# A change to a kernel

A Trainium2 kernel in Tile for eight cores. Each change is traced through the code before it is run; then its result is given, and at the end why.

## The inputs

From the reference program:

~~~python
kernel_name = 'mk_adaln_ffn_d1_seqx_r4_7fd389'
~~~

The reference program's inputs, by name, type and shape, before any split over the cores:

~~~text
x: bfloat16 [16, 256, 512]
cond_2048: bfloat16 [16, 512]
L0_cond_Wq: bfloat16 [256, 256]
L0_cond_Wk: bfloat16 [256, 256]
L0_cond_Wv: bfloat16 [256, 256]
L0_cond_b: bfloat16 [1]
L0_ffn_w_gate_up: bfloat16 [4096, 512]
L0_ffn_w_proj: bfloat16 [512, 2048]
~~~

## The kernel

This version passes the check below.

~~~python
import concourse.tile as tile
import concourse.bass as bass
from concourse import mybir
from concourse.masks import make_identity
BF = mybir.dt.bfloat16
F32 = mybir.dt.float32
I32 = mybir.dt.int32
U16 = mybir.dt.uint16
AF = mybir.ActivationFunctionType
ALU = mybir.AluOpType
AX = mybir.AxisListType
GROUP = [list(range(8))]
EPS = 1.1920928955078125e-07
SAFE = 64.0
def input_shard_spec():
    c = ("core_a", "core_b", "hbm")
    return {
        "x": (c, None, None),
        "cond_2048": (c, None),
        "L0_ffn_w_gate_up": (c, None),
        "L0_ffn_w_proj": (None, c),
    }
def kernel(tc, ins, outs):
    nc = tc.nc
    out = outs[0]
    x, cond = ins["x"], ins["cond_2048"]
    with tc.sbuf_pool(name="cs", bufs=1) as cs, \
         tc.sbuf_pool(name="wk", bufs=2) as wk, \
         tc.psum_pool(name="ps3", bufs=1) as ps3, \
         tc.psum_pool(name="ps1", bufs=2) as ps1, \
         tc.psum_pool(name="psV", bufs=1) as psV, \
         tc.psum_pool(name="psG", bufs=2) as psG, \
         tc.manual_schedule():
        wqkv = cs.tile([128, 3, 2, 256], BF, name="wqkv")
        xt = cs.tile([128, 4, 512], BF, name="xt")
        wg = cs.tile([128, 3072], BF, name="wg")
        mrow = cs.tile([8, 128], BF, name="mrow")
        xr = x[:, :, :].rearrange("b (k p) t -> p b k t", p=128)
        def load_w(i, n):
            nc.sync.dma_start(out=wqkv[:, i], in_=ins[n][:, :].rearrange("(a p) c -> p a c", p=128))
        wsrc = ins["L0_ffn_w_gate_up"][:, :].rearrange("(a p) d -> p a d", p=128)
        wdst = wg[:, 0:2048].rearrange("p (a d) -> p a d", a=4)
        load_w(0, "L0_cond_Wq")
        load_w(1, "L0_cond_Wk")
        nc.sync.dma_start(out=xt[:, 0:2], in_=xr[:, 0])
        nc.sync.dma_start(out=wdst, in_=wsrc)
        load_w(2, "L0_cond_Wv")
        nc.sync.dma_start(out=mrow[:], in_=cond[:, :].rearrange("b (k p) -> (b k) p", p=128))
        nc.sync.dma_start(out=xt[:, 2:4], in_=xr[:, 1])
        nc.sync.dma_start(out=wg[:, 2048:3072].rearrange("p (a d) -> p a d", a=4),
                          in_=ins["L0_ffn_w_proj"][:, :].rearrange("(a p) d -> p a d", p=128))
        warm = cs.tile([128, 512], BF, name="warm")
        nc.vector.memset(warm[:], 0.0)
        one = cs.tile([128, 1], F32, name="one")
        nc.vector.memset(one[:], 1.0)
        ones_bf = cs.tile([128, 1], BF, name="ones_bf")
        nc.vector.memset(ones_bf[:], 1.0)
        mhalf = cs.tile([128, 1], F32, name="mhalf")
        nc.vector.memset(mhalf[:], -0.5)
        tdum = cs.tile([128, 1], F32, name="tdum")
        nc.scalar.activation(tdum[:], one[:], AF.Exp)
        ident = cs.tile([128, 128], BF, name="ident")
        make_identity(nc, ident[:])
        pidx = cs.tile([128, 1], I32, name="pidx")
        nc.gpsimd.iota(pidx[:], pattern=[[0, 1]], base=0, channel_multiplier=1)
        jidx = cs.tile([128, 128], I32, name="jidx")
        nc.gpsimd.iota(jidx[:], pattern=[[1, 128]], base=0, channel_multiplier=0)
        ph = cs.tile([128, 1], I32, name="ph")
        nc.vector.tensor_scalar(ph[:], pidx[:], 4, None, op0=ALU.arith_shift_right)
        par = cs.tile([128, 1], I32, name="par")
        nc.vector.tensor_scalar(par[:], ph[:], 1, None, op0=ALU.bitwise_and)
        jh = cs.tile([128, 128], I32, name="jh")
        nc.vector.tensor_scalar(jh[:], jidx[:], 4, None, op0=ALU.arith_shift_right)
        phf = cs.tile([128, 1], F32, name="phf")
        nc.vector.tensor_copy(phf[:], ph[:])
        eo = cs.tile([128, 2], F32, name="eo")
        nc.vector.tensor_scalar(eo[:, 0:1], par[:], 0, None, op0=ALU.is_equal)
        nc.vector.tensor_scalar(eo[:, 1:2], par[:], 1, None, op0=ALU.is_equal)
        bdiag = cs.tile([128, 128], F32, name="bdiag")
        nc.vector.tensor_scalar(bdiag[:], jh[:], phf[:, 0:1], None, op0=ALU.is_equal)
        wps = ps3.tile([128, 3, 512], F32, name="wps", tag="t3")
        for _ in range(7):
            nc.tensor.matmul(wps[:, 0], warm[:, 0:128], warm[:], start=True, stop=True)
        wT = cs.tile([128, 3, 2, 256], BF, name="wT")
        def wtrans(i):
            tp = psG.tile([128, 2, 256], BF, name="tp", tag="g")
            for cb in range(2):
                for ob in range(2):
                    nc.tensor.transpose(tp[:, cb, ob * 128:(ob + 1) * 128],
                                        wqkv[:, i, ob, cb * 128:(cb + 1) * 128], ident[:])
            if i == 0:
                nc.scalar.mul(wT[:, 0], tp[:], 0.25)
            else:
                nc.vector.tensor_copy(wT[:, i], tp[:])
        mcol = cs.tile([128, 8], F32, name="mcol")
        def mask_cols():
            mps = psV.tile([128, 8], BF, name="mps", tag="v")
            nc.tensor.transpose(mps[:], mrow[:], ident[0:8, 0:8])
            nc.vector.tensor_copy(mcol[:], mps[:])
        qs, ks, vs, yT = {}, {}, {}, {}
        def qkv(c, first=False):
            b, ob = divmod(c, 2)
            osl = slice(ob * 128, ob * 128 + 128)
            qp = psG.tile([128, 512], F32, name="qp", tag="g")
            for cb in range(2):
                nc.tensor.matmul(qp[:], wT[:, 0, cb, osl], xt[:, 2 * b + cb], start=cb == 0, stop=cb == 1)
            kp = psG.tile([128, 512], F32, name="kp", tag="g")
            for cb in range(2):
                nc.tensor.matmul(kp[:], wT[:, 1, cb, osl], xt[:, 2 * b + cb], start=cb == 0, stop=cb == 1)
            kt = cs.tile([128, 512], BF, name=f"kt{c}")
            qe = cs.tile([128, 2, 512], BF, name=f"qe{c}")
            qm = wk.tile([128, 1], F32, name="qm")
            km = wk.tile([128, 1], F32, name="km")
            qk = wk.tile([128, 1], F32, name="qk")
            g = wk.tile([128, 2], F32, name="g")
            nc.vector.tensor_reduce(out=qm[:], in_=qp[:], op=ALU.max, axis=AX.X, apply_absolute_value=True)
            nc.vector.tensor_reduce(out=km[:], in_=kp[:], op=ALU.max, axis=AX.X, apply_absolute_value=True)
            if first:
                nc.scalar.copy(kt[:], kp[:])
            else:
                nc.vector.tensor_copy(kt[:], kp[:])
            nc.vector.tensor_mul(qk[:], qm[:], km[:])
            bp = psV.tile([128, 1], F32, name="bp", tag="v")
            nc.tensor.matmul(bp[:], bdiag[:], qk[:], start=True, stop=True)
            nc.vector.scalar_tensor_tensor(g[:], bp[:].broadcast_to([128, 2]), SAFE, eo[:],
                                           op0=ALU.is_le, op1=ALU.mult)
            nc.vector.tensor_scalar(qe[:, 0], qp[:], g[:, 0:1], None, op0=ALU.mult)
            if first:
                nc.scalar.mul(qe[:, 1], qp[:], g[:, 1:2])
            else:
                nc.vector.tensor_scalar(qe[:, 1], qp[:], g[:, 1:2], None, op0=ALU.mult)
            qs[c], ks[c] = qe, kt
        def vproj(b, h):
            if h == 0:
                va = cs.tile([128, 4, 16, 17], BF, name=f"va{b}")
                vs[b] = va
                nc.gpsimd.tensor_copy(va[:, :, :, 16],
                                      mcol[:, 4 * b:4 * b + 4].unsqueeze(2).broadcast_to([128, 4, 16]))
            va = vs[b]
            vp = psG.tile([128, 2, 16, 16], F32, name="vp", tag="g")
            for j in range(2):
                tb = 2 * h + j
                for cb in range(2):
                    nc.tensor.matmul(vp[:, j].rearrange("p a d -> p (a d)"),
                                     xt[:, 2 * b + cb, tb * 128:(tb + 1) * 128], wT[:, 2, cb],
                                     start=cb == 0, stop=cb == 1)
            for j in range(2):
                tb = 2 * h + j
                nc.vector.tensor_scalar(va[:, tb, :, 0:16], vp[:, j], mcol[:, 4 * b + tb:4 * b + tb + 1], None,
                                        op0=ALU.mult)
        sc, pt = {}, {}
        def scores(k):
            c, pr, kb = k // 8, (k % 8) // 4, k % 4
            t3 = ps3.tile([128, 3, 512], F32, name="t3")
            t1 = ps1.tile([128, 512], F32, name="t1")
            for i in range(4):
                r = 32 * i
                nc.tensor.matmul(t3[:, i] if i < 3 else t1[:], ks[c][r:r + 32, kb * 128:(kb + 1) * 128],
                                 qs[c][r:r + 32, pr], start=True, stop=True)
            sc[k] = (t3, t1)
        def exp_a(k):
            p = wk.tile([128, 4, 512], BF, name="p", bufs=9)
            nc.scalar.activation(p[:, 0:3], sc[k][0][:], AF.Exp)
            pt[k] = p
        def exp_b(k):
            nc.scalar.activation(pt[k][:, 3], sc[k][1][:], AF.Exp)
        pvt = {}
        def pv_head(c, pr, i):
            b, ob = divmod(c, 2)
            if i == 0:
                pvt[c, pr] = psV.tile([128, 4, 4, 17], F32, name="pv", tag="v")
            pv = pvt[c, pr]
            k0 = 8 * c + 4 * pr
            for qb in range(4):
                for kb in range(4):
                    nc.tensor.matmul(pv[:, qb, i], pt[k0 + kb][:, i, qb * 128:(qb + 1) * 128],
                                     vs[b][:, kb, 8 * ob + 2 * i + pr], start=kb == 0, stop=kb == 3)
            if i == 3:
                if pr == 0:
                    yT[c] = cs.tile([128, 4, 128], BF, name=f"y{c}")
                y = yT[c]
                rc = wk.tile([128, 4, 4], F32, name="rc")
                nc.vector.reciprocal(rc[:], pv[:, :, :, 16])
                nc.vector.tensor_tensor(y[:].rearrange("p q (h e d) -> p q h e d", e=2, d=16)[:, :, :, pr],
                                        pv[:, :, :, 0:16], rc[:].unsqueeze(3).broadcast_to([128, 4, 4, 16]),
                                        op=ALU.mult)
        WG = cs.tile([128, 8, 4, 512], BF, name="WG")
        WP = cs.tile([128, 8, 2, 512], BF, name="WP")
        def ternary(lo, hi, tag):
            n = (hi - lo) // 64
            w3 = wg[:, lo:hi].rearrange("p (g e) -> p g e", e=64)
            wa = wk.tile([128, hi - lo], BF, name=f"wa{tag}", bufs=1)
            am = wk.tile([128, n], F32, name=f"am{tag}", bufs=1)
            sq = wk.tile([128, n], BF, name=f"sc{tag}", bufs=1)
            th = wk.tile([128, n], F32, name=f"th{tag}", bufs=1)
            big = wk.tile([128, hi - lo], BF, name=f"big{tag}", bufs=1)
            sg = wk.tile([128, hi - lo], BF, name=f"sg{tag}", bufs=1)
            nc.vector.tensor_scalar(wa[:].bitcast(U16), wg[:, lo:hi].bitcast(U16), 0x7FFF, None, op0=ALU.bitwise_and)
            yield
            nc.vector.tensor_reduce(out=am[:], in_=w3, op=ALU.add, axis=AX.X, apply_absolute_value=True)
            nc.vector.tensor_scalar(sq[:], am[:], 1.0 / 64.0, 1e-8, op0=ALU.mult, op1=ALU.max)
            nc.vector.tensor_scalar(th[:], sq[:], 0.501953125, None, op0=ALU.mult)
            yield
            nc.vector.tensor_tensor(big[:].rearrange("p (g e) -> p g e", e=64),
                                    wa[:].rearrange("p (g e) -> p g e", e=64),
                                    th[:].unsqueeze(2).broadcast_to([128, n, 64]), op=ALU.is_gt)
            yield
            nc.vector.scalar_tensor_tensor(sg[:].bitcast(U16).rearrange("p (g e) -> p g e", e=64),
                                           w3.bitcast(U16), 0x8000,
                                           sq[:].bitcast(U16).unsqueeze(2).broadcast_to([128, n, 64]),
                                           op0=ALU.bitwise_and, op1=ALU.bitwise_or)
            yield
            nc.vector.tensor_tensor(sg[:], sg[:], big[:], op=ALU.mult)
            yield sg
        def run(gen):
            r = None
            for r in gen:
                pass
            return r
        def send_gu(q):
            mine = cs.tile([128, 4, 512], BF, name="mine_gu")
            for kb2 in range(2):
                tp = psG.tile([128, 2, 512], BF, name="tpw", tag="g")
                for j in range(2):
                    kb = 2 * kb2 + j
                    for rb in range(4):
                        nc.tensor.transpose(tp[:, j, rb * 128:(rb + 1) * 128],
                                            q[:, rb * 512 + kb * 128:rb * 512 + kb * 128 + 128], ident[:])
                nc.vector.tensor_copy(mine[:, 2 * kb2:2 * kb2 + 2], tp[:])
            with tc.collective(replica_groups=GROUP, shared_outs=[WG[:]], sems=1) as cc:
                inc = cc.remote_dma_broadcast_einops(WG[:].rearrange("p r a f -> p r (a f)"),
                                                     mine[:].rearrange("p a f -> p (a f)"),
                                                     remote_sem=cc.sems[0], repeat="R p f -> S p R f")
                cc.wait_inc(cc.sems[0], inc, acquire=[WG[:]])
        def send_p(q):
            mine = cs.tile([128, 2, 512], BF, name="mine_p")
            tp = psG.tile([128, 2, 512], BF, name="tpw", tag="g")
            for hb in range(2):
                for db in range(4):
                    nc.tensor.transpose(tp[:, hb, db * 128:(db + 1) * 128],
                                        q[:, db * 256 + hb * 128:db * 256 + hb * 128 + 128], ident[:])
            nc.vector.tensor_copy(mine[:], tp[:])
            with tc.collective(replica_groups=GROUP, shared_outs=[WP[:]], sems=1) as cc:
                inc = cc.remote_dma_broadcast_einops(WP[:].rearrange("p r a f -> p r (a f)"),
                                                     mine[:].rearrange("p a f -> p (a f)"),
                                                     remote_sem=cc.sems[0], repeat="R p f -> S p R f")
                cc.wait_inc(cc.sems[0], inc, acquire=[WP[:]])
        hT, h2T, gut = {}, {}, {}
        def gu_mm(c, u, tail=False):
            if u == 0:
                hT[c] = wk.tile([128, 16, 128], BF, name="h")
                h2T[c] = wk.tile([128, 16, 128], BF, name="h2")
            if tail and u % 2:
                gt = ps1.tile([128, 512], F32, name="gu1", tag="t1")
            else:
                gt = psG.tile([128, 512], F32, name="gu", tag="g")
            gu = gt[:].rearrange("p (a f) -> p a f", a=4)
            for i in range(4):
                hb = 2 * u + (i % 2)
                r = hb // 4 + (4 if i >= 2 else 0)
                for kb in range(4):
                    nc.tensor.matmul(gu[:, i], WG[:, r, kb, (hb % 4) * 128:(hb % 4) * 128 + 128], yT[c][:, kb],
                                     start=kb == 0, stop=kb == 3)
            gut[c, u] = gu
        def gu_act(c, u):
            gu = gut[c, u]
            h, h2 = hT[c], h2T[c]
            th = wk.tile([128, 2, 128], BF, name="tanh", bufs=3)
            nc.scalar.activation(th[:], gu[:, 0:2], AF.Tanh, scale=0.5)
            sl = wk.tile([128, 2, 128], BF, name="sl", bufs=3)
            nc.vector.scalar_tensor_tensor(sl[:], th[:], 1.0, gu[:, 0:2], op0=ALU.add, op1=ALU.mult)
            nc.vector.tensor_tensor(h[:, 2 * u:2 * u + 2], sl[:], gu[:, 2:4], op=ALU.mult)
            nc.gpsimd.tensor_tensor(h2[:, 2 * u:2 * u + 2], h[:, 2 * u:2 * u + 2],
                                    h[:, 2 * u:2 * u + 2], op=ALU.mult)
        ppt, invt = {}, {}
        def sumsq(c, tail=False):
            ss = (psG if tail else psV).tile([128, 1], F32, name="ss", tag="g" if tail else "v")
            for hb in range(16):
                nc.tensor.matmul(ss[:], h2T[c][:, hb], ones_bf[:], start=hb == 0, stop=hb == 15)
            v = wk.tile([128, 1], F32, name="v")
            nc.vector.tensor_scalar(v[:], ss[:], 1.0 / 2048.0, 4.0 * EPS, op0=ALU.mult, op1=ALU.add)
            inv = wk.tile([128, 1], F32, name="inv")
            nc.gpsimd.tensor_tensor(inv[:], v[:], mhalf[:], op=ALU.pow)
            invt[c] = inv
        def proj(c, part):
            if part == 0:
                ppt[c] = psV.tile([128, 512], F32, name="pp", tag="v")
            for hb in range(4 * part, 4 * part + 4):
                nc.tensor.matmul(ppt[c][:], hT[c][:, hb], WP[:, hb // 2, hb % 2], start=hb == 0, stop=hb == 15)
        def finish(c):
            b, ob = divmod(c, 2)
            o = cs.tile([128, 512], BF, name=f"o{c}")
            nc.vector.scalar_tensor_tensor(o[:], ppt[c][:], invt[c][:, 0:1], xt[:, c], op0=ALU.mult, op1=ALU.add)
            every = cs.tile([128, 8, 512], BF, name=f"every{c}")
            with tc.collective(replica_groups=GROUP, shared_outs=[every[:]], sems=1) as cc:
                inc = cc.remote_dma_broadcast_einops(every[:], o[:], remote_sem=cc.sems[0],
                                                     repeat="R p f -> S p R f")
                cc.wait_inc(cc.sems[0], inc, acquire=[every[:]])
            dst = out[:, ob * 128:(ob + 1) * 128, :].rearrange("(r b) p t -> b p r t", b=2)
            nc.sync.dma_start(out=dst[b], in_=every[:])
        wtrans(0)
        wtrans(1)
        qkv(0, first=True)
        scores(0)
        wtrans(2)
        mask_cols()
        qgu = run(ternary(0, 2048, "gu"))
        fill = {k: [] for k in range(40)}
        def at(k, cost, fn, *a, **kw):
            fill[k].append((fn, a, kw))
        at(0, 0, vproj, 0, 0)
        at(0, 0, vproj, 0, 1)
        at(1, 0, qkv, 1)
        at(3, 0, send_gu, qgu)
        at(4, 0, lambda: send_p(run(ternary(2048, 3072, "p"))))
        at(5, 0, qkv, 2)
        at(6, 0, vproj, 1, 0)
        at(6, 0, vproj, 1, 1)
        at(7, 0, qkv, 3)
        for c in range(4):
            for pr in range(2):
                for i in range(4):
                    at(8 * c + 4 * pr + 4, 0, pv_head, c, pr, i)
        pend = {k: [] for k in range(48)}
        def gu_at(k, c, u):
            fill[k].append((gu_mm, (c, u), {}))
            pend[k + 1].append((c, u))
        tail = []
        gk = 10
        for c in range(3):
            gk = max(gk, 8 * (c + 1) + 1)
            for u in range(8):
                if gk < 32:
                    gu_at(gk, c, u)
                    gk += 1
                else:
                    tail.append((c, u))
            pk = gk + 1
            if pk + 3 < 32:
                base = pk if pk % 4 == 1 else pk + (1 - pk) % 4
                at(base, 0, sumsq, c)
                at(base, 0, proj, c, 0)
                at(base, 0, proj, c, 1)
                at(base + 1, 0, proj, c, 2)
                at(base + 1, 0, proj, c, 3)
                at(base + 1, 0, finish, c)
                last_done = c
        for k in range(32):
            exp_a(k)
            for cu in pend[k]:
                gu_act(*cu)
            exp_b(k)
            for fn, a, kw in fill[k]:
                fn(*a, **kw)
            if k < 31:
                scores(k + 1)
        for cu in pend[32]:
            gu_act(*cu)
        for fn, a, kw in fill[32]:
            fn(*a, **kw)
        for c, u in tail:
            gu_mm(c, u, tail=True)
            gu_act(c, u)
        for c in range(last_done + 1, 3):
            for p in range(4):
                proj(c, p)
            sumsq(c, tail=True)
            finish(c)
        for u in range(8):
            gu_mm(3, u, tail=True)
            gu_act(3, u)
        for p in range(4):
            proj(3, p)
        sumsq(3, tail=True)
        finish(3)
~~~

## The check

Each version is built for the chip and then run in the instruction-level simulator with its race detector on. The run must end, and the outputs must be finite and agree with the reference within bounds. A version can fail by a data race, a semaphore race, a deadlock, NaN or inf, wrong values, a read of memory that it has not written, or a refusal by the build. The simulator fills memory that was never written with NaN and refuses most reads of bytes that still belong to an earlier tile. Tile gives a tile its slot at its first write; tiles of one tag take their slots in the order in which the code first writes them, while other ready work may be reordered; a deadlock over slots is found when the kernel is built.

## Change 1, to the kernel above

~~~diff
--- before.py
+++ after.py
@@ -43,9 +43,10 @@
         load_w(0, "L0_cond_Wq")
         load_w(1, "L0_cond_Wk")
         nc.sync.dma_start(out=xt[:, 0:2], in_=xr[:, 0])
-        nc.sync.dma_start(out=wdst, in_=wsrc)
+        nc.sync.dma_start(out=wdst[:, 0:2], in_=wsrc[:, 0:2])
+        nc.sync.dma_start(out=mrow[:], in_=cond[:, :].rearrange("b (k p) -> (b k) p", p=128))
         load_w(2, "L0_cond_Wv")
-        nc.sync.dma_start(out=mrow[:], in_=cond[:, :].rearrange("b (k p) -> (b k) p", p=128))
+        nc.sync.dma_start(out=wdst[:, 2:4], in_=wsrc[:, 2:4])
         nc.sync.dma_start(out=xt[:, 2:4], in_=xr[:, 1])
         nc.sync.dma_start(out=wg[:, 2048:3072].rearrange("p (a d) -> p a d", a=4),
                           in_=ins["L0_ffn_w_proj"][:, :].rearrange("(a p) d -> p a d", p=128))
@@ -78,6 +79,10 @@
         nc.vector.tensor_scalar(eo[:, 1:2], par[:], 1, None, op0=ALU.is_equal)
         bdiag = cs.tile([128, 128], F32, name="bdiag")
         nc.vector.tensor_scalar(bdiag[:], jh[:], phf[:, 0:1], None, op0=ALU.is_equal)
+        b64 = cs.tile([128, 128], BF, name="b64")
+        nc.vector.memset(b64[:], 0.0)
+        nc.vector.memset(b64[0:64, 0:64], 1.0)
+        nc.vector.memset(b64[64:128, 64:128], 1.0)
         wps = ps3.tile([128, 3, 512], F32, name="wps", tag="t3")
         for _ in range(7):
             nc.tensor.matmul(wps[:, 0], warm[:, 0:128], warm[:], start=True, stop=True)
@@ -177,116 +182,101 @@
                                      vs[b][:, kb, 8 * ob + 2 * i + pr], start=kb == 0, stop=kb == 3)
             if i == 3:
                 if pr == 0:
-                    yT[c] = cs.tile([128, 4, 128], BF, name=f"y{c}")
+                    yT[c] = cs.tile([128, 4, 2, 64], BF, name=f"y{c}")
                 y = yT[c]
                 rc = wk.tile([128, 4, 4], F32, name="rc")
                 nc.vector.reciprocal(rc[:], pv[:, :, :, 16])
-                nc.vector.tensor_tensor(y[:].rearrange("p q (h e d) -> p q h e d", e=2, d=16)[:, :, :, pr],
+                nc.vector.tensor_tensor(y[:, :, pr].rearrange("p q (h d) -> p q h d", d=16),
                                         pv[:, :, :, 0:16], rc[:].unsqueeze(3).broadcast_to([128, 4, 4, 16]),
                                         op=ALU.mult)
-        WG = cs.tile([128, 8, 4, 512], BF, name="WG")
-        WP = cs.tile([128, 8, 2, 512], BF, name="WP")
-        def ternary(lo, hi, tag):
-            n = (hi - lo) // 64
-            w3 = wg[:, lo:hi].rearrange("p (g e) -> p g e", e=64)
-            wa = wk.tile([128, hi - lo], BF, name=f"wa{tag}", bufs=1)
-            am = wk.tile([128, n], F32, name=f"am{tag}", bufs=1)
-            sq = wk.tile([128, n], BF, name=f"sc{tag}", bufs=1)
-            th = wk.tile([128, n], F32, name=f"th{tag}", bufs=1)
-            big = wk.tile([128, hi - lo], BF, name=f"big{tag}", bufs=1)
-            sg = wk.tile([128, hi - lo], BF, name=f"sg{tag}", bufs=1)
-            nc.vector.tensor_scalar(wa[:].bitcast(U16), wg[:, lo:hi].bitcast(U16), 0x7FFF, None, op0=ALU.bitwise_and)
-            yield
-            nc.vector.tensor_reduce(out=am[:], in_=w3, op=ALU.add, axis=AX.X, apply_absolute_value=True)
-            nc.vector.tensor_scalar(sq[:], am[:], 1.0 / 64.0, 1e-8, op0=ALU.mult, op1=ALU.max)
-            nc.vector.tensor_scalar(th[:], sq[:], 0.501953125, None, op0=ALU.mult)
-            yield
-            nc.vector.tensor_tensor(big[:].rearrange("p (g e) -> p g e", e=64),
-                                    wa[:].rearrange("p (g e) -> p g e", e=64),
-                                    th[:].unsqueeze(2).broadcast_to([128, n, 64]), op=ALU.is_gt)
-            yield
-            nc.vector.scalar_tensor_tensor(sg[:].bitcast(U16).rearrange("p (g e) -> p g e", e=64),
-                                           w3.bitcast(U16), 0x8000,
-                                           sq[:].bitcast(U16).unsqueeze(2).broadcast_to([128, n, 64]),
-                                           op0=ALU.bitwise_and, op1=ALU.bitwise_or)
-            yield
-            nc.vector.tensor_tensor(sg[:], sg[:], big[:], op=ALU.mult)
-            yield sg
-        def run(gen):
-            r = None
-            for r in gen:
-                pass
-            return r
-        def send_gu(q):
-            mine = cs.tile([128, 4, 512], BF, name="mine_gu")
-            for kb2 in range(2):
-                tp = psG.tile([128, 2, 512], BF, name="tpw", tag="g")
-                for j in range(2):
-                    kb = 2 * kb2 + j
-                    for rb in range(4):
-                        nc.tensor.transpose(tp[:, j, rb * 128:(rb + 1) * 128],
-                                            q[:, rb * 512 + kb * 128:rb * 512 + kb * 128 + 128], ident[:])
-                nc.vector.tensor_copy(mine[:, 2 * kb2:2 * kb2 + 2], tp[:])
-            with tc.collective(replica_groups=GROUP, shared_outs=[WG[:]], sems=1) as cc:
-                inc = cc.remote_dma_broadcast_einops(WG[:].rearrange("p r a f -> p r (a f)"),
-                                                     mine[:].rearrange("p a f -> p (a f)"),
-                                                     remote_sem=cc.sems[0], repeat="R p f -> S p R f")
-                cc.wait_inc(cc.sems[0], inc, acquire=[WG[:]])
-        def send_p(q):
-            mine = cs.tile([128, 2, 512], BF, name="mine_p")
-            tp = psG.tile([128, 2, 512], BF, name="tpw", tag="g")
-            for hb in range(2):
-                for db in range(4):
-                    nc.tensor.transpose(tp[:, hb, db * 128:(db + 1) * 128],
-                                        q[:, db * 256 + hb * 128:db * 256 + hb * 128 + 128], ident[:])
-            nc.vector.tensor_copy(mine[:], tp[:])
-            with tc.collective(replica_groups=GROUP, shared_outs=[WP[:]], sems=1) as cc:
-                inc = cc.remote_dma_broadcast_einops(WP[:].rearrange("p r a f -> p r (a f)"),
-                                                     mine[:].rearrange("p a f -> p (a f)"),
-                                                     remote_sem=cc.sems[0], repeat="R p f -> S p R f")
-                cc.wait_inc(cc.sems[0], inc, acquire=[WP[:]])
+        WA = [cs.tile([128, 8, 1024], BF, name=f"WA{i}") for i in range(3)]
+        wst = {}
+        def w_load(i, evac):
+            tp = psG.tile([128, 1024], BF, name="tpw", tag="g")
+            for j in range(8):
+                if i < 2:
+                    src = wg[:, (2 * i + j % 2) * 512 + (j // 2) * 128:][:, 0:128]
+                else:
+                    src = wg[:, 2048 + (j % 4) * 256 + (j // 4) * 128:][:, 0:128]
+                nc.tensor.transpose(tp[:, j * 128:(j + 1) * 128], src, ident[:])
+            raw = wk.tile([128, 1024], BF, name="wraw")
+            if evac == "act":
+                nc.scalar.copy(raw[:], tp[:])
+            else:
+                nc.vector.tensor_copy(raw[:], tp[:])
+            ab = wk.tile([128, 1024], BF, name="wabs")
+            nc.vector.tensor_scalar(ab[:].bitcast(U16), raw[:].bitcast(U16), 0x7FFF, None, op0=ALU.bitwise_and)
+            wst[i] = (raw, ab)
+        def w_scale(i):
+            raw, ab = wst[i]
+            half = wk.tile([128, 1024], BF, name="whalf")
+            for j in range(2):
+                sp = psG.tile([128, 512], F32, name="sp", tag="g")
+                nc.tensor.matmul(sp[:], b64[:], ab[:, j * 512:(j + 1) * 512], start=True, stop=True)
+                nc.vector.tensor_scalar(half[:, j * 512:(j + 1) * 512], sp[:], 1.0 / 128.0, 0.5e-8,
+                                        op0=ALU.mult, op1=ALU.max)
+            wst[i] = (raw, ab, half)
+        def w_send(i):
+            raw, ab, half = wst[i]
+            nc.vector.tensor_tensor(ab[:], ab[:], half[:], op=ALU.is_gt)
+            nc.vector.tensor_scalar(raw[:].bitcast(U16), raw[:].bitcast(U16), 0x8000, None, op0=ALU.bitwise_and)
+            nc.vector.tensor_tensor(raw[:].bitcast(U16), raw[:].bitcast(U16), half[:].bitcast(U16),
+                                    op=ALU.bitwise_or)
+            mine = cs.tile([128, 1024], BF, name=f"mine{i}")
+            nc.vector.tensor_tensor(mine[:], raw[:], ab[:], op=ALU.mult)
+            with tc.collective(replica_groups=GROUP, shared_outs=[WA[i][:]], sems=1) as cc:
+                inc = cc.remote_dma_broadcast_einops(WA[i][:], mine[:], remote_sem=cc.sems[0],
+                                                     repeat="R p f -> S p R f")
+                cc.wait_inc(cc.sems[0], inc, acquire=[WA[i][:]])
         hT, h2T, gut = {}, {}, {}
-        def gu_mm(c, u, tail=False):
-            if u == 0:
+        HBS = ((0, 1, 4, 5), (8, 9, 12, 13), (2, 3, 6, 7), (10, 11, 14, 15))
+        def gu_mm(hc, u, tail=False):
+            c, pr = divmod(hc, 2)
+            if pr == 0 and u == 0:
                 hT[c] = wk.tile([128, 16, 128], BF, name="h")
                 h2T[c] = wk.tile([128, 16, 128], BF, name="h2")
             if tail and u % 2:
                 gt = ps1.tile([128, 512], F32, name="gu1", tag="t1")
             else:
                 gt = psG.tile([128, 512], F32, name="gu", tag="g")
-            gu = gt[:].rearrange("p (a f) -> p a f", a=4)
-            for i in range(4):
-                hb = 2 * u + (i % 2)
-                r = hb // 4 + (4 if i >= 2 else 0)
+            gu = gt[:].rearrange("p (a f) -> p a f", a=8)
+            ysl = yT[c][:, :, pr]
+            for i in range(8):
+                hb = HBS[u][i % 4]
+                r = hb // 4 + (4 if i >= 4 else 0)
+                wv = WA[(hb % 4) // 2][:, r].rearrange("p (k f) -> p k f", k=4)
                 for kb in range(4):
-                    nc.tensor.matmul(gu[:, i], WG[:, r, kb, (hb % 4) * 128:(hb % 4) * 128 + 128], yT[c][:, kb],
+                    nc.tensor.matmul(gu[:, i], wv[:, kb, (hb % 2) * 128:(hb % 2) * 128 + 128], ysl[:, kb],
                                      start=kb == 0, stop=kb == 3)
-            gut[c, u] = gu
-        def gu_act(c, u):
-            gu = gut[c, u]
-            h, h2 = hT[c], h2T[c]
-            th = wk.tile([128, 2, 128], BF, name="tanh", bufs=3)
-            nc.scalar.activation(th[:], gu[:, 0:2], AF.Tanh, scale=0.5)
-            sl = wk.tile([128, 2, 128], BF, name="sl", bufs=3)
-            nc.vector.scalar_tensor_tensor(sl[:], th[:], 1.0, gu[:, 0:2], op0=ALU.add, op1=ALU.mult)
-            nc.vector.tensor_tensor(h[:, 2 * u:2 * u + 2], sl[:], gu[:, 2:4], op=ALU.mult)
-            nc.gpsimd.tensor_tensor(h2[:, 2 * u:2 * u + 2], h[:, 2 * u:2 * u + 2],
-                                    h[:, 2 * u:2 * u + 2], op=ALU.mult)
+            gut[hc, u] = gu
+        def gu_act(hc, u):
+            c, pr = divmod(hc, 2)
+            gu = gut[hc, u]
+            th = wk.tile([128, 4, 64], BF, name="tanh", bufs=3)
+            nc.scalar.activation(th[:], gu[:, 0:4], AF.Tanh)
+            sl = wk.tile([128, 4, 64], BF, name="sl", bufs=3)
+            nc.vector.scalar_tensor_tensor(sl[:], th[:], 1.0, gu[:, 0:4], op0=ALU.add, op1=ALU.mult)
+            hd = hT[c][:, 4 * u:4 * u + 4].rearrange("p j (i e d) -> p j i e d", e=2, d=16)[:, :, :, pr]
+            h2d = h2T[c][:, 4 * u:4 * u + 4].rearrange("p j (i e d) -> p j i e d", e=2, d=16)[:, :, :, pr]
+            nc.vector.tensor_tensor(hd, sl[:].rearrange("p j (i d) -> p j i d", d=16),
+                                    gu[:, 4:8].rearrange("p j (i d) -> p j i d", d=16), op=ALU.mult)
+            nc.gpsimd.tensor_tensor(h2d, hd, hd, op=ALU.mult)
         ppt, invt = {}, {}
         def sumsq(c, tail=False):
             ss = (psG if tail else psV).tile([128, 1], F32, name="ss", tag="g" if tail else "v")
             for hb in range(16):
                 nc.tensor.matmul(ss[:], h2T[c][:, hb], ones_bf[:], start=hb == 0, stop=hb == 15)
             v = wk.tile([128, 1], F32, name="v")
-            nc.vector.tensor_scalar(v[:], ss[:], 1.0 / 2048.0, 4.0 * EPS, op0=ALU.mult, op1=ALU.add)
+            nc.vector.tensor_scalar(v[:], ss[:], 0.25 / 2048.0, EPS / 16.0, op0=ALU.mult, op1=ALU.add)
             inv = wk.tile([128, 1], F32, name="inv")
             nc.gpsimd.tensor_tensor(inv[:], v[:], mhalf[:], op=ALU.pow)
             invt[c] = inv
-        def proj(c, part):
-            if part == 0:
-                ppt[c] = psV.tile([128, 512], F32, name="pp", tag="v")
-            for hb in range(4 * part, 4 * part + 4):
-                nc.tensor.matmul(ppt[c][:], hT[c][:, hb], WP[:, hb // 2, hb % 2], start=hb == 0, stop=hb == 15)
+        def proj(c, lo, hi, tail=False):
+            if lo == 0:
+                ppt[c] = (psG if tail else psV).tile([128, 512], F32, name="pp", tag="g" if tail else "v")
+            for j in range(lo, hi):
+                hb = HBS[j // 4][j % 4]
+                nc.tensor.matmul(ppt[c][:], hT[c][:, j], WA[2][:, hb // 2, (hb % 2) * 512:(hb % 2) * 512 + 512], start=j == 0, stop=j == 15)
         def finish(c):
             b, ob = divmod(c, 2)
             o = cs.tile([128, 512], BF, name=f"o{c}")
@@ -302,74 +292,93 @@
         wtrans(1)
         qkv(0, first=True)
         scores(0)
-        wtrans(2)
-        mask_cols()
-        qgu = run(ternary(0, 2048, "gu"))
-        fill = {k: [] for k in range(40)}
-        def at(k, cost, fn, *a, **kw):
+        w_load(0, "act")
+        w_scale(0)
+        fill = {k: [] for k in range(64)}
+        post = {k: [] for k in range(64)}
+        def at(k, fn, *a, **kw):
             fill[k].append((fn, a, kw))
-        at(0, 0, vproj, 0, 0)
-        at(0, 0, vproj, 0, 1)
-        at(1, 0, qkv, 1)
-        at(3, 0, send_gu, qgu)
-        at(4, 0, lambda: send_p(run(ternary(2048, 3072, "p"))))
-        at(5, 0, qkv, 2)
-        at(6, 0, vproj, 1, 0)
-        at(6, 0, vproj, 1, 1)
-        at(7, 0, qkv, 3)
+        at(0, mask_cols)
+        at(0, w_send, 0)
+        at(1, wtrans, 2)
+        at(1, vproj, 0, 0)
+        at(1, vproj, 0, 1)
+        at(2, w_load, 1, "dve")
+        at(2, w_scale, 1)
+        at(3, w_send, 1)
+        at(4, qkv, 1)
+        at(6, w_load, 2, "dve")
+        at(6, w_scale, 2)
+        at(7, w_send, 2)
+        at(9, vproj, 1, 0)
+        at(10, vproj, 1, 1)
+        at(10, qkv, 2)
+        at(14, qkv, 3)
+        START = 7
+        pending = []
+        gq = [(hc, u) for hc in range(8) for u in range(4)]
+        pj = []
+        for hc in range(8):
+            base = 4 * hc + 4
+            c, pr = divmod(hc, 2)
+            spread = (0, 0, 1, 1) if pr == 0 else (0, 0, 1, 1)
+            for i in range(4):
+                at(base + spread[i], pv_head, c, pr, i)
+        done_at = {}
+        k = START
+        late = []
+        for hc, u in gq:
+            k = max(k, 4 * hc + 4 + 2)
+            if k < 32:
+                at(k, gu_mm, hc, u)
+                post[k + 1].append((hc, u))
+                done_at[hc] = k + 1
+                k += 1
+            else:
+                late.append((hc, u))
+        proj_done = -1
         for c in range(4):
-            for pr in range(2):
-                for i in range(4):
-                    at(8 * c + 4 * pr + 4, 0, pv_head, c, pr, i)
-        pend = {k: [] for k in range(48)}
-        def gu_at(k, c, u):
-            fill[k].append((gu_mm, (c, u), {}))
-            pend[k + 1].append((c, u))
-        tail = []
-        gk = 10
-        for c in range(3):
-            gk = max(gk, 8 * (c + 1) + 1)
-            for u in range(8):
-                if gk < 32:
-                    gu_at(gk, c, u)
-                    gk += 1
-                else:
-                    tail.append((c, u))
-            pk = gk + 1
-            if pk + 3 < 32:
-                base = pk if pk % 4 == 1 else pk + (1 - pk) % 4
-                at(base, 0, sumsq, c)
-                at(base, 0, proj, c, 0)
-                at(base, 0, proj, c, 1)
-                at(base + 1, 0, proj, c, 2)
-                at(base + 1, 0, proj, c, 3)
-                at(base + 1, 0, finish, c)
-                last_done = c
+            if 2 * c + 1 in done_at and (2 * c + 1, 0) not in late and not any(x[0] == 2 * c + 1 for x in late):
+                b = done_at[2 * c + 1] + 1
+                while b % 4 != 2:
+                    b += 1
+                if b + 1 < 32:
+                    at(b, sumsq, c)
+                    at(b, proj, c, 0, 8)
+                    at(b + 1, proj, c, 8, 16)
+                    at(b + 1, finish, c)
+                    proj_done = c
         for k in range(32):
             exp_a(k)
-            for cu in pend[k]:
+            for cu in post[k]:
                 gu_act(*cu)
             exp_b(k)
             for fn, a, kw in fill[k]:
                 fn(*a, **kw)
             if k < 31:
                 scores(k + 1)
-        for cu in pend[32]:
+        for cu in post[32]:
             gu_act(*cu)
-        for fn, a, kw in fill[32]:
-            fn(*a, **kw)
-        for c, u in tail:
-            gu_mm(c, u, tail=True)
-            gu_act(c, u)
-        for c in range(last_done + 1, 3):
-            for p in range(4):
-                proj(c, p)
+        for kk in (32, 33):
+            for fn, a, kw in fill[kk]:
+                fn(*a, **kw)
+        todo = [c for c in range(proj_done + 1, 4)]
+        prev = None
+        for j, (hc, u) in enumerate(late):
+            if todo and todo[0] < hc // 2 and todo[0] < 3:
+                c = todo.pop(0)
+                if prev:
+                    gu_act(*prev)
+                    prev = None
+                sumsq(c)
+                proj(c, 0, 16)
+                finish(c)
+            gu_mm(hc, u, tail=True)
+            if prev:
+                gu_act(*prev)
+            prev = (hc, u)
+        gu_act(*prev)
+        for c in todo:
+            proj(c, 0, 16, tail=True)
             sumsq(c, tail=True)
             finish(c)
-        for u in range(8):
-            gu_mm(3, u, tail=True)
-            gu_act(3, u)
-        for p in range(4):
-            proj(3, p)
-        sumsq(3, tail=True)
-        finish(3)
~~~

### Trace

1. Hunks in order.
 - Loads: `wdst` is split into halves [0:2] and [2:4], and the `mrow` load moves earlier.
 - New constant `b64` [128,128] BF.
 - `yT[c]` becomes [128,4,2,64], parity-major.
 - `WG`, `WP`, `ternary`, `send_gu` and `send_p` are replaced by `WA[0..2]` [128,8,1024] and `w_load`, `w_scale`, `w_send` (tags wraw, wabs, whalf; psG "g").
 - `gu_mm`/`gu_act` work on half-chunks `hc` with `HBS`.
 - `sumsq` constants and `proj` ranges change.
 - The schedule uses `fill`, `post` and `late`.

2. Loads. The halves of `wdst` cover columns 0:1024 and 1024:2048, so all of `wg[:, 0:2048]` is still written. `w_load(0)` reads rb 0 and 1 (first half), `w_load(1)` reads rb 2 and 3. `mrow` is loaded before `mask_cols`. Every byte has a writer.

3. `b64`: three memsets on one engine, overlapping, with dependencies tracked by Tile; partition starts are 0 and 64. It is the stationary operand in BF against `ab` in BF, with F32 output. It sums over each 64 partitions.

4. Are the groups of 64 the same as before? The old groups ran along the free axis of `wg`. After the transpose of a 128-column block that axis lies on partitions, so rows 0:64 and 64:128 are exactly two groups. `sp` holds each sum broadcast over its group. `half` = bf16(max(sum/128, 0.5e-8)), which is half the old `sq`.

5. Is `ab > half` the old threshold 0.501953125·sq? That factor is 0.5·(1+1/256). The next bf16 above `half` is larger by 2^-7/m with mantissa m in [1,2), that is by more than 1/256. A bf16 `ab` above `half` is therefore also above the old threshold, and the converse is plain. The decisions match apart from summation order. The sign bit OR `half`, times the 0/1 mask, gives ±s/2 or a zero.

6. Scales. The gate is g/2, so `AF.Tanh` without `scale=0.5` is tanh(g/2). `sl` = (tanh+1)·g/2 = silu(g). Times up/2 gives h = silu·up/2. Mean of h² is M/4, with M the true mean. `proj` with halved weights gives P/4, so `inv` must be 4/sqrt(M+EPS). `v` = 0.25·M/4 + EPS/16 = (M+EPS)/16, and its -0.5 power is that value.

7. Weight layout. For i<2, j=(kb, rb%2), placed at `j*128`. The reader takes `wv[:, kb, (hb%2)*128...]` with k=4, f=256, from `WA[(hb%4)//2]`, and r=hb//4 plus 4 for up. hb=13: r=3, 13%4=1, so `WA[0]`, odd half: rb=1. hb=14 uses `WA[1]`, rb=2. For i=2, j=(hb%2, db); the source ends at 2048+768+128+128=3072, in bounds. `proj` reads r=hb//2 and `(hb%2)*512`. All agree.

8. Token and channel layout. `ysl[:, kb]` is [128,64] in order (h,d). `gu` is 8×64 F32, one bank. `hd` selects e=pr in (i e d), so channel i*32+pr*16+d is restored. `hT[:, j]` holds block `HBS[j//4][j%4]`, which `proj` looks up. `sumsq` sums all 16 in any order. Each `hT` block is whole only after both parities, checked in step 11.

9. Legality. `hd` has free dims (4,4,16), the form of the former y write. The DVE multiply has one PSUM input, `gu[:, 4:8]`. GpSimd touches only `h2d` and `hd` in SBUF, consistent with the Trainium skill's PSUM page, which bars GpSimd from PSUM. The bitwise operations on U16 stay in SBUF. `tp` of 1024 BF is one 2 KiB bank with even contiguous runs. Each gu group runs start to stop before the next opens, so bit clearing does not hit an open sum.

10. Space. `WA` is 48 KiB, as `WG`+`WP` were. The new wk tags take 12 KiB against about 18 KiB removed. PSUM is still 3+2+1+2 banks.

11. Schedule by hand. hc0: k=7..10; hc1: 11..14; hc2: 15..18; hc3: 19..22; hc4: 23..26; hc5: 27..30; (6,0) at 31; the late list is (6,1)..(7,3). pv for hc0 ends at k=5, for hc5 at 25, for hc6 at 29: each before use. `WA[0]` is sent at 0, `WA[1]` at 3, used at 9; `WA[2]` at 7, used at 18. `done_at[1]`=15 gives sumsq/proj(0) at 18,19; `done_at[3]`=23 gives 26,27; c=2 gets b=34 and stays for the tail.

12. Can the single psV slot deadlock? pv stays open from 4hc+4 to 4hc+5. `qkv`, which allocates `bp`, sits at 4 (listed before pv), 10 and 14. sumsq/proj sit at 18–19 and 26–27; pv occupies 16–17, 20–21, 24–25, 28–29. No allocation falls inside an open pv. hc7's heads run in `fill[32]` and `fill[33]`, then sumsq(2).

13. psG with two slots: does a pending `gu` block? `gu_mm` is the last "g" user in a step, and its `gu_act` is issued in the next step before any fill. At k=10 `qkv(2)` precedes `gu_mm(0,3)`. In the tail at most two gu tiles are pending, alternating between t1 and g. wraw/wabs/whalf third uses at k=6 follow `w_send(0)` at k=0.

14. h slots: `hT[2]` is first written at k=24, after proj(0) at 19; `hT[3]` at 32, after proj(1) at 27. The p tiles: p[4hc] is last read at 4hc+5, and its slot returns at 4hc+9. vproj(1) at 9,10 precedes pv at 20; `wtrans(2)` and `mask_cols` precede vproj(0).

15. Tail: before (6,1), chunk 2 pops and finishes with all of hc4 and hc5 acted. After the loop, the last `gu_act` precedes proj(3), which uses "g". `finish(3)` reads both results. Three weight collectives have separate targets, sources and semaphores, waited with `acquire=[WA[i][:]]`.

16. No fault stands. The riskiest new access is pv held open across two steps in the one-slot psV pool, closed by `while b % 4 != 2` and the qkv steps 4, 10 and 14. The version should pass; remaining doubt is in the unseen collective machinery.

Verdict before the run: it passes the check (chance of passing: 88 in 100).

### Result

The version passed the check.

## Why change 1 passed

A near version deadlocked:

~~~text
concourse.bass_interp.DeadlockException: Deadlock detected!
Tile bp_1352 (needed by I-1353, InstMatmult from kernel.py::129) is waiting for a slot of tag 'v' of pool 'psV' (bufs=1); all of that tag's slots are held by pp_1312.
If the tiles on a line above must be live at the same time, raise bufs= for their tag or give some of them another tag.
Core 0, ins I-1354, InstTensorScalarPtr from kernel.py::130 deadlocked waiting for instruction I-1353, InstMatmult from kernel.py::129 to complete in instruction I-1354
Core 0, ins I-1355, InstTensorScalarPtr from kernel.py::132 deadlocked waiting for instruction I-1354, InstTensorScalarPtr from kernel.py::130 to complete in instruction I-1355
[cut]
~~~

From that version to this one:

~~~diff
--- before.py
+++ after.py
@@ -313,6 +313,6 @@
         at(9, vproj, 1, 0)
         at(10, vproj, 1, 1)
-        at(11, qkv, 2)
-        at(19, qkv, 3)
+        at(10, qkv, 2)
+        at(14, qkv, 3)
         START = 7
         pending = []
~~~

The easiest place to break is the pool `psV` with `bufs=1`, because `mps`, `bp`, `pv`, `ss` and `pp` all share its tag "v". `pp` stays open across two steps. For chunk 0, `done_at[1]` is 15, and `while b % 4 != 2` moves b from 16 to 18. So `at(b, proj, c, 0, 8)` runs at 18, while `at(b + 1, proj, c, 8, 16)` and `finish` run at 19.

In the near version, `at(19, qkv, 3)` was registered before that second half, so within step 19 it ran first. Its `bp` needed the slot that `pp` held, and `pp` could be released only after matmuls and a read that come later in the code. The message says this: `bp_1352` waits for tag 'v', and all slots are held by `pp_1312`. The message names no call, but the schedule leaves only one pair, `qkv(3)` and chunk 0's `pp`, since no other `bp` is written while a `pp` is open.

`at(14, qkv, 3)` is the line that keeps this right: at 14 no `pv` is open (12–13, then 16–17) and no `pp` is open. It still precedes `scores(24)`, issued at step 23. Step 11 was also free, so moving `qkv(2)` to 10 does not bear on this deadlock. The rule, one slot released only after its last use, comes from the message and Tile's slot behaviour. The deadlocked build gives no program for a chip.

The trace in hindsight. The forecast was right. Step 12 decided it: it lists the qkv steps 4, 10 and 14 beside sumsq/proj at 18–19 and 26–27 and pv at 16–17, 20–21, 24–25 and 28–29, and the recount agrees. Its conclusion speaks only of an open `pv`, and step 16 likewise names `pv`. The near run shows that `pp`, open from 18 to 19, matters too, though step 12's numbers also clear it. Step 16 left the collective machinery open as unseen; the passing run settles that for the simulator only.

To carry over. When work is scheduled into numbered steps over a one-slot PSUM tag under `tc.manual_schedule()`, list every allocator of that tag and check that none runs, in registration order within the step, between the first write and the last read of a tile held across steps.
